# A change to a kernel

A Trainium2 kernel in raw Bass. Each change is traced through the code before it is run; then its result is given, and at the end why.

## The inputs

From the reference program:

~~~python
kernel_name = 'mk_lm_tower_d1_tok_ids512_r4_48e948'
~~~

The reference program's inputs, by name, type and shape:

~~~text
x: int32 [16, 512]
L0_tok_emb_table: float32 [16, 89]
L0_tok_proj_w: float32 [528, 39]
L0_tok_proj_b: float32 [39]
L0_attn_W_qkv: float32 [128, 384]
L0_attn_b_qkv: float32 [384]
L0_attn_W_out: float32 [128, 128]
L0_attn_b_out: float32 [128]
L0_ffn_router_w: float32 [128, 8]
L0_ffn_router_b: float32 [8]
L0_ffn_Wi: float32 [8, 128, 512]
L0_ffn_Wh: float32 [8, 128, 512]
L0_ffn_b: float32 [8, 512]
L0_ffn_Wo: float32 [8, 128, 128]
L0_ffn_bo: float32 [8, 128]
~~~

## The kernel

This version passes the check below. Parts that the changes do not touch are left out, as marked.

~~~python
import concourse.bass as bass
from collections import namedtuple
from concourse import mybir
from contextlib import ExitStack
def lm_tower_kernel(nc, x_ids, frame_ids, emb_table, proj_w, proj_b, w_qkv, b_qkv, w_out, b_out,
                    router_w, router_b, wi, wh, b_lstm, wo, bo,
                    dft, vocab_col, vocab_rows, frame_rows, ident_dram, head_ones, band, parity, expert_m8, out):
    f32, f16, bf16, i32 = mybir.dt.float32, mybir.dt.float16, mybir.dt.bfloat16, mybir.dt.int32
    u16 = mybir.dt.uint16
    ALU = mybir.AluOpType
    ACT = mybir.ActivationFunctionType
    X = mybir.AxisListType.X
    P = 128
    STEPS, SEQ = x_ids.shape
    VOCAB, D_EMB = 16, 89
    D = w_out.shape[0]
    D_ENC = D - D_EMB
    NFFT, NFREQ = dft.shape[0], dft.shape[2]
    NFR = SEQ // NFFT + 1
    HEADS, DH = 8, 16
    NW = 64
    TF = SEQ - NW
    CH = TF // NW
    PAD = 8
    QB = 16
    KB = QB + 2 * PAD
    NBLK = TF // QB
    HB = NBLK // 2
    E = wi.shape[0]
    K = 2
    TILES = SEQ // P
    EPS = 1e-5
    W_SCALE, V_SCALE = 2.0 ** 6, 2.0 ** 8
    UNSCALE = 1.0 / (W_SCALE * V_SCALE)
    I, F, G, O = 0, 1, 2, 3
    ORDER = (I, G, F, O)
    HI, LO = 0, 1
    NG = 4
    Q_SCALE = 2.0 ** 4
    SP_AT = dict(ids=-16, qbd=-3, vz=1, rows=25, wrow=28)
    PE_AT = dict(emb=-10, xT=-6, qkv=-5, summary=-2, window=0, feature=6, values=12, proj=15, projT=16, x2T=19,
                 logits=21, maskT=25)
    ACT_AT = dict(h=-10, xT=-6, qkv=-5, split=-4, summary=0, window=3, pr_hi=7, feature=8, proj=15, x2T=19,
                  choice=21, maskT=25)
    DVE_AT = dict(onehot=-14, moments=-9, xn=-8, pw=-4, q_lo=-4, kv_lo=-3, v_win=-2, w_max=-1, s_max=1, s_sub=2, w_sum=3,
                  w_out=4, s_sum=5, s_norm=6, f_max=7, p_lo=8, p_T=9, f_sum=10, f_part=10, attn=13,
                  moments2=16, xn2=17, x_lo=20, choice1=21, choice2=21, weights=22)
    EARLY = 16
    LAG = 16
    MASKS_AT = 26
    YT_AT, YBACK_AT, YADD_AT = 5, 6, 7
    WT0 = 64
    XM_AT = 30
    ENC0 = 32
    ctx = ExitStack()
    with ctx:
        def sb(name, shape, dt=f32):
            return ctx.enter_context(nc.sbuf_tensor(name, shape, dt))
        def pb(name, shape, dt=f32):
            return ctx.enter_context(nc.psum_tensor(name, shape, dt))
        def sem(name):
            return ctx.enter_context(nc.semaphore(name))
        wi_sb = sb("wi_sb", [P, E, 2, 4 * P], f16)
        wh_sb = sb("wh_sb", [P, E, 4 * P])
        wo_sb = sb("wo_sb", [P, E, P])
        bias_sb = sb("bias_sb", [P, E, 4])
        C = sb("C", [P, E, K * SEQ])
        H = sb("H", [P, E, K * SEQ])
# ... lines 69 to 75 left out
        roww = sb("roww", [P, 2, SEQ])
        z32 = sb("z32", [P, SEQ])
        rows = sb("rows", [P, SEQ])
        table = sb("table", [ENC0 + NFR, D])
# ... lines 80 to 106 left out
        state0 = sb("state0", [P, 3, E])
        yT_sb = attn[:, :]
        wqkv_sb = sb("wqkv_sb", [P, 3 * D])
        bqkv_sb = sb("bqkv_sb", [P, 3])
        wout_sb = sb("wout_sb", [P, D])
        rw_sb = sb("rw_sb", [P, E])
        rb_sb = sb("rb_sb", [P, E])
        bo_sb = sb("bo_sb", [P, D])
        bout_sb = sb("bout_sb", [P, 1])
        ident = sb("ident", [P, P])
        identb = sb("identb", [P, P], bf16)
        hones = sb("hones", [P, P])
        band_sb = sb("band_sb", [P, KB], f32)
# ... lines 120 to 125 left out
        gates = pb("gates", [P, 2, K * SEQ])
        yp = pb("yp", [P, SEQ])
        FB = pb("FB", [P, SEQ])
        FA = pb("FA", [P, 2, SEQ])
        Place = namedtuple("Place", "rows table h_sb stats mv veps rstd xn xnT qT kw kf vw vf prod ids ew red red2 red3 oW diag diag16 vwin pr prT vwj vp vp16 khl wred attn x32 lg m4 mkw mk_sel mk_swap mw mrow wT qz pr16 prT16 FA FB")
        def place(FA, FB, rows, table, h_sb, stats, mv, veps, rstd, xn, xnT, qT, kw, kf, vw, vf, prod, ew, red, red2, red3, oW,
                  diag, vwin, pr, wred, attn, m4):
# ... lines 133 to 135 left out
            lg = pr[:, 0:8 * TILES * E].rearrange("p (i t e) -> p i t e", i=8, t=TILES)
            mkw = pr[:, 256:256 + TILES * (WT0 + E)].rearrange("p (t e) -> p t e", t=TILES)
            mk_sel, mk_swap = mkw[:, :, 0:E], mkw[:, :, E:2 * E]
            mw = mkw[:, :, WT0:WT0 + E]
            mrow = ew[0:K * E, 0:SEQ // 2].bitcast(f16)
            wT = rows[WT0:WT0 + E, :]
            qz = pr[:, :].bitcast(f16).rearrange("p (j c q v) -> p j c q v", j=NBLK, c=2, v=2)
            pr16, prT16 = pair16(pr[:, :], NBLK * KB), pair16(prT[:, :], NBLK * KB)
# ... lines 144 to 148 left out
            diag16 = diag[:, :, :, :].rearrange("p j g d -> p (j g d)").bitcast(f16) \
                .rearrange("p (j m v) -> p j m v", j=NBLK, v=2)
            return Place(rows, table, h_sb, stats, mv, veps, rstd, xn, xnT, qT, kw, kf, vw, vf, prod, ids, ew, red, red2, red3, oW, diag, diag16, vwin, pr, prT, vwj, vp, vp16, khl, wred, attn, x32, lg, m4, mkw, mk_sel, mk_swap, mw, mrow, wT, qz, pr16, prT16, FA, FB)
        tokens = lambda ap: ap.rearrange("p (t d) -> p t d", t=TILES)
        small, few = C[:, 5, 0:SEQ], C[:, 6, 0:SEQ]
        rows0, table0 = Cx[:, 0:SEQ], Cx[0:ENC0 + NFR, SEQ:SEQ + D]
        diag0_flat = wh_sb[:, :, :].rearrange("p e n -> p (e n)")[:, 0:NBLK * NG * 2 * DH]
        kf0, vf0 = H[:, 3, 0:TF + 2 * PAD], H[:, 4, 0:TF + 2 * PAD]
        places = [
            place(gates[:, 0, :].rearrange("p (r n) -> p r n", r=2), gates[:, 1, 0:SEQ], rows0, table0, tokens(C[:, 4, 0:SEQ]),
                  few[:, 0:6 * TILES].rearrange("p (t a) -> p t a", t=TILES),
# ... lines 160 to 170 left out
        def gate_at(gate, e):
            return {I: e % 2, G: 2 + e % 2, F: 4, O: 5}[gate]
        TANH_C = gate_at(F, 0)
        NBJ = STEPS * NFR
# ... lines 175 to 177 left out
        VH, GP = VOCAB // 2, 64
# ... lines 179 to 189 left out
        SC = 384
        NSC = VH * NBJ // SC
        sq = [tmp[0:NP2, 0:2, b * SEQ:b * SEQ + SC] for b in range(2)]
        enc_dram = nc.dram_tensor("enc_scratch", (NBJ, D_ENC), f32, kind="Internal").ap()
        mask_dram = nc.dram_tensor("mask_scratch", (STEPS, K * E, SEQ), f16, kind="Internal").ap()
        mw_dram = nc.dram_tensor("mw_scratch", (STEPS, E, SEQ), f32, kind="Internal").ap()
# ... lines 196 to 237 left out
        s_row_in = [sem("s_row_in0"), sem("s_row_in1")]
        s_z = sem("s_z")
        s_wohalf = sem("s_wohalf")
        s_y = sem("s_y")
        s_yT = sem("s_yT")
        s_yback = sem("s_yback")
        s_yadd = sem("s_yadd")
        s_out = sem("s_out")
        names = """ids enc onehot emb hsb bnst bnag veps rstd xn xnTp xnT qp kp vp q k v qbd vwin vz
            pw sw mw dw ew rw iw ow owr ow_c pf sf mf df ef rf if_ uf S mS dS eS rS iS prT O of0
            khi vhi qhi qlo klo vlo pn phi plo cf attn projT projS proj h2 bnst2 bnag2 veps2 rstd2 xn2 x2p xhi x32 xlo lgp lg m1 eq1 ix1 im1 k1 l2 m2
            eq2 ix2 im2 k2 dd ed sd w0 w1 wa wb sel ne sw_ mwc mwp mrow wT mout wout ybo"""
        S = {n: sem("f_" + n) for n in names.split()}
        def is_zero(b):
            return isinstance(b, int) and b == 0
        def is_one(b):
            return isinstance(b, int) and b == 1
        def run_front(front, t, s):
            if s == -1:
                front(t, 0)
                if t - LAG >= -EARLY:
                    front(t - LAG, 1)
                return
            if s == 0 and t < LAG:
                front(t + NG * E - LAG, 1)
            if 0 < s < STEPS - 1:
                front(t, s + 1)
            if s + 2 < STEPS and t >= NG * E - EARLY:
                front(t - NG * E, s + 2)
        def run_steps(step):
            for s in range(STEPS):
                step(s, s % 2, s == 0, s == STEPS - 1)
        def gates_to(s, e, g):
            if s == 0:
                return e * (NG - 1) + (g + 1 if g < 2 else NG - 1)
            return E * (NG - 1) + ((s - 1) * E + e) * NG + g + 1
        def width(s):
            return SEQ if s in (0, STEPS - 1) else K * SEQ
        def copies_to(s, e):
            n, full = (s - 1) * E + e + 1, (STEPS - 2) * E
            return 16 * (K * min(n, full) + max(0, n - full))
        def row(ap):
            return ap.rearrange("(a n) -> a n", a=1)
        def col(ap):
            return ap.rearrange("(n a) -> n a", a=1)
        consts = [
            (wqkv_sb[:, :], w_qkv), (bqkv_sb[:, :], b_qkv), (wout_sb[:, :], w_out),
            (rw_sb[:, :], router_w), (rb_sb[:, :], row(router_b).to_broadcast([P, E])), (bo_sb[WT0:WT0 + E, :], bo),
            (bout_sb[:, :], col(b_out)), (ident[:, :], ident_dram), (hones[:, :], head_ones), (band_sb[:, :], band),
            (par_sb[:, :], parity), (m8_sb[:, :], expert_m8), (vcol[:, :], vocab_col),
            (bias_sb[:, :, :], b_lstm),
# ... lines 289 to 292 left out
        def _(sp):
            def load(dst, src, s):
                sp.dma_start(dst, src).then_inc(s, 16)
# ... lines 296 to 302 left out
            for dst, src in consts:
                load(dst, src, s_const)
            load(places[0].ids, x_ids[0:1, :].to_broadcast([VOCAB, SEQ]), S["ids"])
            load(wi_st.rearrange("p a (b n) -> p (a b) n", b=2), wi.rearrange("e i n -> i e n"), s_wi_load)
            sp.wait_ge(s_enc_sb, 2)
# ... lines 308 to 311 left out
            load(table[0:ENC0 + NFR, :], emb_table, s_wo_load)
            load(wo_sb[:, :, :], wo.rearrange("e i n -> i e n"), s_wo_load)
            sp.wait_ge(s_enc_out, 32)
            def front(t, b):
                B = places[min(b, 1)]
                if t == SP_AT["ids"] and b:
                    sp_ids(b)
                if t == SP_AT["qbd"]:
                    sp.wait_ge(S["qlo"], b + 1)
                    if b >= 2:
                        sp.wait_ge(S["O"], b)
                    else:
                        sp.wait_ge(s_zero, b + 1)
                        if b:
# ... lines 326 to 342 left out
                if t == SP_AT["wrow"]:
                    sp.wait_ge(S["wT"], b + 1)
                    if b:
                        sp.wait_ge(S["wout"], 16 * b)
                    load(mw_dram[b, :, :], B.wT, S["wout"])
            def sp_ids(b):
                B = places[min(b, 1)]
# ... lines 350 to 356 left out
                sp.wait_ge(s_enc_out, 32)
                load(B.ids, x_ids[bass.ds(b, 1), :].to_broadcast([VOCAB, SEQ]), S["ids"])
                load(B.table[ENC0:ENC0 + NFR, D_EMB:D],
                     enc_dram.rearrange("(b j) o -> b j o", j=NFR)[bass.ds(b, 1), :, :].rearrange("a j o -> (a j) o"),
                     S["enc"])
            def mask_in(s, e):
# ... lines 363 to 372 left out
                sp.dma_start(masks[:, e % 2, :, :], src.rearrange("(a k) t -> a k t", a=1)
                             .to_broadcast([P, K, SEQ])).then_inc(s_mask_in[e % 2], 16)
            def rows_in(s, e):
                if e == 0:
                    sp.wait_ge(S["wout"], (s + 1) * 16)
                n = s * E + e
                if n >= 2:
                    sp.wait_ge(s_z, n - 1)
                sp.dma_start(roww[:, e % 2, :], mw_dram[s, e:e + 1, :].to_broadcast([P, SEQ])) \
                    .then_inc(s_row_in[e % 2], 16)
            def copy_c(s, e):
                n = (s - 1) * E + e
                sp.wait_ge(s_c, n + 1)
                if n:
                    sp.wait_ge(s_c_swap, n)
                if s == 1:
                    sp.wait_ge(s_fill, 2 * E)
                    sp.wait_ge(S["ybo"], 1)
                    sp.wait_ge(S["wout"], 16)
                for k in range(width(s) // SEQ):
                    sp.dma_start(Cx[:, k * SEQ:(k + 1) * SEQ], C[:, e, (1 - k) * SEQ:(2 - k) * SEQ]).then_inc(s_c_copy, 16)
            def copy_h(s, e):
                n = (s - 1) * E + e
                sp.wait_ge(s_h, n + 1)
                if n:
                    sp.wait_ge(s_h_swap, n)
                if s == 1:
                    sp.wait_ge(s_fill, 2 * E)
                for k in range(width(s) // SEQ):
                    sp.dma_start(Hx[:, k * SEQ:(k + 1) * SEQ], H[:, e, (1 - k) * SEQ:(2 - k) * SEQ]).then_inc(s_h_copy, 16)
            def store(s, par):
                sp.wait_ge(s_yadd, s + 1)
                sp.wait_ge(s_enc_out, 32)
                sp.dma_start(out[bass.ds(s, 1), :, :].rearrange("a (t p) d -> p (a t) d", p=P),
                             h2[:, par, :, :]).then_inc(s_out, 16)
            def store_halves():
                s, n = STEPS - 1, TILES // 2
                for r in range(2):
                    sp.wait_ge(s_yadd, s + 1 + r)
                    sp.dma_start(out[s, r * n * P:(r + 1) * n * P, :].rearrange("(t p) d -> p t d", p=P),
                                 h2[:, s % 2, r * n:(r + 1) * n, :]).then_inc(s_out, 16)
            def step(s, par, first, last):
                for t in range(NG * E):
                    e, g = t // NG, t % NG
                    if t == 9 and not first:
                        store(s - 1, 1 - par)
                    run_front(front, t, s)
                    if g == 0 and e < E - 1 and not first:
                        copy_c(s, e + 1)
                    elif g == 0 and e == E - 1 and not last:
                        copy_c(s + 1, 0)
                    if g == 1 and e < E - 2:
                        mask_in(s, e + 2)
                    if g == 2 and e < E - 2 and not first:
                        copy_h(s, e + 2)
                    elif g == 2 and e >= E - 2 and not last:
                        copy_h(s + 1, e + 2 - E)
                    if t in (MASKS_AT, MASKS_AT + 1) and not last:
                        mask_in(s + 1, t - MASKS_AT)
                    if g == 3 and e < E - 1:
                        rows_in(s, e + 1)
                    elif g == 3 and not last:
                        rows_in(s + 1, 0)
# ... lines 436 to 444 left out
            store_halves()
            sp.wait_ge(s_out, 16 * (STEPS + 1))
        @block.tensor
        def _(pe):
            mm = nc.tensor.matmul
            def keep_busy(n):
                for _ in range(n):
                    mm(yp[:, :], zeros[:, 0:P], zeros[:, 0:SEQ], start=True, stop=True)
            zeros = xnT[:, :].bitcast(f16)
            pe.wait_ge(s_warm, 1)
            keep_busy(9)
            pe.wait_ge(s_dft_lo, 1)
            for c in range(NSC):
# ... lines 458 to 460 left out
                for r in range(2):
                    for g in range(2):
                        at = GP if g == 0 else 0
                        for v in (HI, LO):
                            last = mm(gates[0:NP2, c % 2, r * SEQ:r * SEQ + SC], dftz[:, v, r, at:at + NP2],
                                      onehot64[:, g * VH * NBJ + c * SC:g * VH * NBJ + (c + 1) * SC],
                                      start=(g == 0 and v == HI), stop=(g == 1 and v == LO))
# ... lines 468 to 471 left out
            for v in range(VH):
                last = mm(FA[0:D_ENC, 0, 0:NBJ], pw_sb[:, v * D_ENC:(v + 1) * D_ENC], mag[:, v * NBJ:(v + 1) * NBJ],
                          start=(v == 0), stop=(v == VH - 1))
            last.then_inc(s_encT, 1)
            pe.wait_ge(s_const, 16 * len(consts))
            pe.wait_ge(s_encT_sb, 1)
            for (c0, n, at) in ((0, P, 0), (P, NBJ - P, 64)):
                last = nc.tensor.transpose(FA[0:n, 1, at:at + D_ENC], encT[:, c0:c0 + n], ident[0:D_ENC, 0:D_ENC])
            last.then_inc(s_enc, 1)
            def front(t, b):
                B = places[min(b, 1)]
                b1 = b + 1
                if t == PE_AT["emb"]:
# ... lines 485 to 490 left out
                    for i in range(TILES):
                        last = mm(B.FA[:, 0, i * D:(i + 1) * D], B.rows[0:ENC0 + NFR, i * P:(i + 1) * P], B.table[:, :],
                                  start=True, stop=True)
                    last.then_inc(S["emb"], 1)
                if t == PE_AT["xT"]:
                    pe.wait_ge(S["xn"], b1)
                    pe.wait_ge(S["hsb"], b1)
                    for i in range(TILES):
                        last = nc.tensor.transpose(B.FA[:, 0, i * P:(i + 1) * P], B.xn[:, i, :], ident[:, :])
                    last.then_inc(S["xnTp"], 1)
                if t == PE_AT["qkv"]:
                    pe.wait_ge(S["xnT"], b1)
                    if b >= 2:
                        pe.wait_ge(S["mrow"], b)
                        pe.wait_ge(S["wT"], b)
                    for j, dst, s in ((0, B.FA[:, 0, :], "qp"), (1, B.FA[:, 1, :], "kp"), (2, B.FB[:, :], "vp")):
                        mm(dst, wqkv_sb[:, j * D:(j + 1) * D], B.xnT[:, :], start=True, stop=True).then_inc(S[s], 1)
                if t == PE_AT["summary"]:
                    pe.wait_ge(S["pw"], b1)
                    pe.wait_ge(S["v"], b1)
                    mm(B.FB[:, :], hones[:, :], B.prod[:, :], start=True, stop=True).then_inc(S["sw"], 1)
                if t == PE_AT["window"]:
                    pe.wait_ge(S["qbd"], 64 * b1)
                    pe.wait_ge(S["klo"], b1)
                    for r in range(2):
                        mm(B.FA[:, r, 0:HB * KB], identb[:, :],
                           bandb[:, :].rearrange("p (a k) -> p a k", a=1).to_broadcast([P, HB, KB]),
                           start=True, stop=False, skip_group_check=True)
                        for jj in range(HB):
                            j = r * HB + jj
                            for qv, kv in ((HI, HI), (HI, LO), (LO, HI)):
                                last = mm(B.FA[:, r, jj * KB:(jj + 1) * KB], B.diag16[:, j, :, qv],
                                          B.khl[:, kv, j * QB:j * QB + KB], start=False,
                                          stop=(jj == HB - 1 and qv == LO), skip_group_check=True)
                    last.then_inc(S["S"], 1)
                if t == PE_AT["feature"]:
                    pe.wait_ge(S["pf"], b1)
                    mm(B.FB[:, 0:TF], hones[:, :], B.prod[:, 0:TF], start=True, stop=True).then_inc(S["sf"], 1)
                if t == PE_AT["values"]:
                    pe.wait_ge(S["prT"], b1)
                    pe.wait_ge(S["vz"], 64 * b1)
                    for j in range(NBLK):
                        for vv, pv in ((HI, HI), (HI, LO), (LO, HI)):
                            last = mm(B.FA[:, j // HB, (j % HB) * KB:(j % HB + 1) * KB], B.diag16[:, j, :, vv],
                                      B.prT16[:, j * KB:(j + 1) * KB, pv], start=(vv == HI and pv == HI), stop=(vv == LO))
                    last.then_inc(S["O"], 1)
                if t == PE_AT["proj"]:
                    pe.wait_ge(S["attn"], b1)
                    mm(B.FA[:, 1, :], wout_sb[:, :], B.attn[:, :], start=True, stop=True).then_inc(S["projT"], 1)
                if t == PE_AT["projT"]:
                    pe.wait_ge(S["projS"], b1)
                    for i in range(TILES):
                        last = nc.tensor.transpose(B.FB[:, i * D:(i + 1) * D], B.xnT[:, i * P:(i + 1) * P], ident[:, :])
                    last.then_inc(S["proj"], 1)
                if t == PE_AT["x2T"]:
                    pe.wait_ge(S["xn2"], b1)
                    for i in range(TILES):
                        last = nc.tensor.transpose(B.FB[:, i * P:(i + 1) * P], B.xn[:, i, :], ident[:, :])
                    last.then_inc(S["x2p"], 1)
                if t == PE_AT["logits"]:
                    pe.wait_ge(S["x32"], b1)
                    pe.wait_ge(S["attn"], b1)
                    for i in range(TILES):
                        last = mm(B.FA[:, 1, i * E:(i + 1) * E], B.x32[:, i * P:(i + 1) * P], rw_sb[:, :], start=True, stop=True)
                    last.then_inc(S["lgp"], 1)
                if t == PE_AT["maskT"]:
                    pe.wait_ge(S["mwc"], b1)
                    pe.wait_ge(S["xlo"], b1)
                    for i in range(TILES):
                        last = nc.tensor.transpose(B.FB[0:WT0 + E, i * P:(i + 1) * P], B.mkw[:, i, :], ident[:, :])
                    last.then_inc(S["mwp"], 1)
            def unit_gate(s, e, g, first):
                gate = ORDER[g]
                n = gates_to(s, e, g)
                slot = (n - 1) % 2
                if n > 2:
                    pe.wait_ge(s_tanh, n - 2)
                if g == 0:
                    pe.wait_ge(s_xm, s * E + e + 1)
                    if not first:
                        pe.wait_ge(s_h_swap, s * E + e - E + 1)
                rows_of = slice(gate * P, (gate + 1) * P)
                fed, other = gates[:, slot, 0:SEQ], gates[:, slot, SEQ:2 * SEQ]
                for wpart, vpart in ((HI, HI), (HI, LO), (LO, HI)):
                    last = mm(fed, wi_sb[:, e, wpart, rows_of], xm[:, e % 2, vpart, :],
                              start=(wpart == HI and vpart == HI), stop=(first and wpart == LO))
                if not first:
                    last = mm(fed, wh_sb[:, e, rows_of], H[:, e, 0:SEQ], start=False, stop=True)
                if width(s) > SEQ:
                    last = mm(other, wh_sb[:, e, rows_of], H[:, e, SEQ:2 * SEQ], start=True, stop=True)
                last.then_inc(s_gate, 1)
            def unit_y(s, e):
                pe.wait_ge(s_z, s * E + e + 1)
                mm(yp[:, :], wo_sb[:, e, :], z32[:, :], start=False, stop=(e == (E - 3 if s == STEPS - 1 else E - 1))).then_inc(s_y, 1)
            def y_bias(s):
                pe.wait_ge(S["wT"], s + 1)
                if s:
                    pe.wait_ge(s_yadd, s)
                mm(yp[:, :], bo_sb[WT0:WT0 + E, :], places[min(s, 1)].wT, start=True, stop=False).then_inc(S["ybo"], 1)
            y_at = lambda i: FA[:, 2 * i // TILES, i % (TILES // 2) * P:(i % (TILES // 2) + 1) * P]
            def y_rows_zero():
                nil = identb[0:1, P // 2:P].rearrange("p (a k) -> p a k", a=1).to_broadcast([1, TILES, P // 2])
                for r in range(2):
                    mm(FA[:, r, 0:SEQ // 2], identb[0:1, :], nil, start=True, stop=False, skip_group_check=True)
            def y_rows(e, i, w, stop):
                return mm(y_at(i), w[:, i * P:(i + 1) * P], wo_sb[:, e, :],
                          start=False, stop=stop, skip_group_check=True)
            def y_rows_last():
                for r in range(2):
                    pe.wait_ge(s_z, STEPS * E + r)
                    for i in range(r * TILES // 2, (r + 1) * TILES // 2):
                        last = y_rows(E - 1, i, H[:, E - 1, 0:SEQ], i % (TILES // 2) == TILES // 2 - 1)
                    last.then_inc(s_yback, 1)
            def y_back(s):
                pe.wait_ge(s_yT, s + 1)
                for i in range(TILES):
                    last = nc.tensor.transpose(yp[:, i * P:(i + 1) * P], yT_sb[:, i * P:(i + 1) * P], ident[:, :])
                last.then_inc(s_yback, 1)
            def step(s, par, first, last):
                if s == 1:
                    pe.wait_ge(s_wh, 3)
                for t in range(NG * E):
                    e, g = t // NG, t % NG
                    if not first or ORDER[g] != F:
                        unit_gate(s, e, g, first)
                    if g == 1 and e == 2:
                        y_bias(s)
                        unit_y(s, 0)
                    if g == 0 and e > 2:
                        unit_y(s, e - 2)
                    elif g == 0 and e < 2 and not first:
                        unit_y(s - 1, e - 2 + E)
                    if t == YBACK_AT and not first:
                        y_back(s - 1)
                    run_front(front, t, s)
            pe.wait_ge(s_const, 16 * len(consts))
            pe.wait_ge(s_pad, 1)
            pe.wait_ge(s_prep, 3)
            def busy_ones(n):
                for _ in range(n):
                    mm(yp[:, :], identb[:, :], identb[:, :].rearrange("p (a k) -> p a k", a=1)
                       .to_broadcast([P, TILES, P]), start=True, stop=True)
            BUSY = {PE_AT["emb"]: 14, PE_AT["qkv"]: 3, PE_AT["summary"]: 18, PE_AT["window"]: 19,
                    PE_AT["feature"]: 12, PE_AT["values"]: 3, PE_AT["projT"]: 15, PE_AT["logits"]: 11,
                    PE_AT["maskT"]: 11, PE_AT["emb"] + NG * E: 13}
            busy_ones(5)
            for t in range(-EARLY, NG * E):
                run_front(front, t, -1)
                busy_ones(BUSY.get(t, 0))
            pe.wait_ge(s_wlo, 3)
            pe.wait_ge(s_wohalf, 1)
            run_steps(step)
            y_rows_zero()
            pe.wait_ge(s_z, STEPS * E - 1)
            for i in range(TILES):
                y_rows(E - 2, i, z32, False)
            pe.wait_ge(s_yT, STEPS)
            for i in range(TILES):
                mm(y_at(i), yT_sb[:, i * P:(i + 1) * P], ident[:, :],
                   start=False, stop=False, skip_group_check=True)
            y_rows_last()
        @block.scalar
        def _(act):
            A = nc.scalar.activation
            act.dma_start(dft_sb, dft.rearrange("n c f -> n (c f)")).then_inc(s_dft_in, 16)
            act.wait_ge(s_pad, 1)
            A(red[:, 0:1], kf[:, 0:1], ACT.Sqrt)
            act.wait_ge(s_dft_in, 16)
            act.wait_ge(s_dz, 1)
            A(dftz[:, HI, :, GP:NP2], dft_sb.rearrange("n (r f) -> n r f", r=2), ACT.Copy, scale=V_SCALE).then_inc(s_dft_hi, 1)
            for c in range(NSC):
                act.wait_ge(s_dft, 2 * c + 2)
                if c >= 2:
                    act.wait_ge(s_msq, c - 1)
                for r in range(2):
                    A(sq[c % 2][:, r, :], gates[0:NP2, c % 2, r * SEQ:r * SEQ + SC], ACT.Square,
                      scale=1.0 / V_SCALE).then_inc(s_sq, 1)
            act.wait_ge(s_msq, NSC)
            A(mag, mag, ACT.Sqrt).then_inc(s_mag, 1)
            def front(t, b):
                B = places[min(b, 1)]
                b1 = b + 1
                if t == ACT_AT["h"]:
                    act.wait_ge(S["emb"], b1)
                    if b >= 2:
                        act.wait_ge(S["h2"], b)
                    A(B.h_sb[:, :, :].rearrange("p t d -> p (t d)"), B.FA[:, 0, :], ACT.Copy).then_inc(S["hsb"], 1)
                if t == ACT_AT["xT"]:
                    act.wait_ge(S["xnTp"], b1)
                    A(B.xnT[:, :], B.FA[:, 0, :], ACT.Copy).then_inc(S["xnT"], 1)
                if t == ACT_AT["qkv"]:
                    act.wait_ge(s_prep, 3)
                    act.wait_ge(S["qp"], b1)
                    if b >= 2:
                        act.wait_ge(S["S"], b)
                    A(B.qT[:, :], B.FA[:, 0, :], ACT.Identity, bias=bqkv_sb[:, 0:1], scale=DH ** -0.5).then_inc(S["q"], 1)
                    act.wait_ge(S["q"], b1)
                    if b >= 2:
                        act.wait_ge(S["mwp"], b)
                    for c in range(2):
                        last = A(B.qz[:, :, c, :, HI], B.qT[:, NW:SEQ].rearrange("p (j q) -> p j q", q=QB), ACT.Copy,
                                 scale=parq[:, c:c + 1])
                    last.then_inc(S["qhi"], 1)
                    act.wait_ge(S["kp"], b1)
                    A(B.kw[:, :], B.FA[:, 1, 0:NW], ACT.Identity, bias=bqkv_sb[:, 1:2])
                    A(B.kf[:, PAD:PAD + TF], B.FA[:, 1, NW:SEQ], ACT.Identity, bias=bqkv_sb[:, 1:2]).then_inc(S["k"], 1)
                    act.wait_ge(S["vp"], b1)
                    A(B.vw[:, :], B.FB[:, 0:NW], ACT.Identity, bias=bqkv_sb[:, 2:3])
                    A(B.vf[:, PAD:PAD + TF], B.FB[:, NW:SEQ], ACT.Identity, bias=bqkv_sb[:, 2:3]).then_inc(S["v"], 1)
                if t == ACT_AT["split"]:
# ... lines 701 to 706 left out
                if t == ACT_AT["summary"]:
                    act.wait_ge(S["dw"], b1)
                    A(B.ew[:, :], B.prod[:, :], ACT.Exp).then_inc(S["ew"], 1)
                if t == ACT_AT["window"]:
                    act.wait_ge(S["dS"], b1)
                    A(B.pr[:, :], B.pr[:, :], ACT.Exp, scale=1.0 / (Q_SCALE * Q_SCALE)).then_inc(S["eS"], 1)
                if t == ACT_AT["pr_hi"]:
                    act.wait_ge(S["pn"], b1)
                    A(B.pr16[:, :, HI], B.vwin[:, :], ACT.Copy, scale=V_SCALE).then_inc(S["phi"], 1)
                if t == ACT_AT["feature"]:
                    act.wait_ge(S["df"], b1)
                    A(B.ew[:, 0:TF], B.prod[:, 0:TF], ACT.Exp).then_inc(S["ef"], 1)
                if t == ACT_AT["proj"]:
                    act.wait_ge(S["projT"], b1)
                    A(B.xnT[:, :], B.FA[:, 1, :], ACT.Identity, bias=bout_sb[:, 0:1]).then_inc(S["projS"], 1)
                if t == ACT_AT["x2T"]:
                    act.wait_ge(S["x2p"], b1)
                    A(B.x32[:, :], B.FB[:, :], ACT.Copy).then_inc(S["x32"], 1)
                    A(xs[:, b % 2, HI, :], B.FB[:, :], ACT.Copy, scale=V_SCALE).then_inc(S["xhi"], 1)
                if t == ACT_AT["choice"]:
                    act.wait_ge(S["dd"], b1)
                    A(B.m4[:, 6, :], B.m4[:, 5, :], ACT.Exp).then_inc(S["ed"], 1)
                if t == ACT_AT["maskT"]:
                    act.wait_ge(S["mwp"], b1)
                    if b >= 2:
                        act.wait_ge(S["mout"], 16 * b)
                    A(B.mrow[:, :], B.FB[0:K * E, :], ACT.Copy).then_inc(S["mrow"], 1)
                    if b >= 2:
                        act.wait_ge(S["wout"], 16 * b)
                        act.wait_ge(S["ybo"], b)
                    A(B.wT, B.FB[WT0:WT0 + E, :], ACT.Copy).then_inc(S["wT"], 1)
            def gate_tanh(s, e, g, first):
                gate = ORDER[g]
                n = gates_to(s, e, g)
                act.wait_ge(s_gate, n)
                m = s * E + e
                if gate == F and m >= 1:
                    act.wait_ge(s_h, m)
                elif gate == O and m >= 1:
                    act.wait_ge(s_h, m)
                elif m >= 2:
                    act.wait_ge(s_c, m - 1)
                A(tmp[:, gate_at(gate, e), 0:width(s)], gates[:, (n - 1) % 2, 0:width(s)], ACT.Tanh, bias=bias_sb[:, e, gate:gate + 1],
                  scale=UNSCALE).then_inc(s_tanh, 1)
            def cell_tanh(s, e):
                act.wait_ge(s_c, s * E + e + 1)
                if s == 0 and e:
                    act.wait_ge(s_h, e)
                A(tmp[:, TANH_C, 0:width(s)], C[:, e, 0:width(s)], ACT.Tanh, scale=0.5).then_inc(s_tc, 1)
            def y_out(s):
                act.wait_ge(s_y, (s + 1) * E if s < STEPS - 1 else (s + 1) * E - 2)
                A(yT_sb, yp[:, :], ACT.Copy).then_inc(s_yT, 1)
            def step(s, par, first, last):
                for t in range(NG * E):
                    e, g = t // NG, t % NG
                    if not first or ORDER[g] != F:
                        gate_tanh(s, e, g, first)
                    if t == YT_AT and not first:
                        y_out(s - 1)
                    if last and e == E - 1 and g == 0:
                        y_out(s)
                    if g == 3:
                        cell_tanh(s, e)
                    run_front(front, t, s)
            def split_wi_hi():
                act.wait_ge(s_wi_load, 16)
                v = wi_st.rearrange("p a (b n) -> p (a b) n", b=2)
                for c0, c1, half in ((0, 2, 0.5), (2, 3, 1.0), (3, 4, 0.5)):
                    A(wi_sb[:, :, HI, c0 * P:c1 * P], v[:, :, c0 * P:c1 * P], ACT.Copy,
                      scale=W_SCALE * half).then_inc(s_whi, 1)
            def fill_other(dst, i):
                for e in range(E):
                    A(dst[:, e, SEQ:2 * SEQ], state0[:, i, e:e + 1].to_broadcast([P, SEQ]), ACT.Copy).then_inc(s_fill, 1)
            def scale_wh():
                act.wait_ge(s_wh_load, 16)
                for c0, c1, half in ((0, 2, 0.5), (2, 3, 1.0), (3, 4, 0.5)):
                    A(wh_sb[:, :, c0 * P:c1 * P], wh_sb[:, :, c0 * P:c1 * P], ACT.Copy,
                      scale=W_SCALE * V_SCALE * 0.5 * half).then_inc(s_wh, 1)
            act.wait_ge(s_pw_in, 48)
            act.wait_ge(s_encT, 1)
            A(encT, FA[0:D_ENC, 0, 0:NBJ], ACT.Identity, bias=pbias).then_inc(s_encT_sb, 1)
            act.wait_ge(s_enc, 1)
            A(encA, FA[:, 1, 0:D_ENC], ACT.Copy).then_inc(s_enc_sb, 1)
            A(encB, FA[0:NBJ - P, 1, 64:64 + D_ENC], ACT.Copy).then_inc(s_enc_sb, 1)
            act.wait_ge(s_const, 16 * len(consts))
            for t in range(-EARLY, NG * E):
                run_front(front, t, -1)
                if t == ACT_AT["h"]:
                    split_wi_hi()
                    A(bias_t[:, :, :], bias_sb[:, :, :], ACT.Tanh).then_inc(s_state0, 1)
                if t == ACT_AT["summary"]:
                    act.wait_ge(s_state0, 2)
                    A(state0[:, 1, :], state0[:, 0, :], ACT.Tanh, scale=0.5).then_inc(s_state0, 1)
                if t == ACT_AT["maskT"]:
                    scale_wh()
                if t == ACT_AT["window"]:
                    act.wait_ge(s_wlo, 3)
                    fill_other(C, 0)
                if t == ACT_AT["feature"]:
                    act.wait_ge(s_state0, 4)
                    fill_other(H, 2)
            run_steps(step)
        @block.vector
        def _(dve):
            V = nc.vector
            TT, TS, STT = V.tensor_tensor, V.tensor_scalar, V.scalar_tensor_tensor
            V.memset(dftz_flat, 0.0).then_inc(s_dz, 1)
            V.memset(xnT[:, :], 0.0).then_inc(s_warm, 1)
            V.memset(pw_sb[32:GP, :], 0.0).then_inc(s_dz, 1)
            dve.wait_ge(s_stft_in, 32)
            for v0, v1 in ((0, 3), (3, 6), (6, 8)):
                for g in range(2):
                    a, n = g * VH + v0, v1 - v0
                    TT(onehot64[:, a * NBJ:(a + n) * NBJ].rearrange("p (v n) -> p v n", n=NBJ),
                       fid.rearrange("p (a n) -> p a n", a=1).to_broadcast([NFFT, n, NBJ]),
                       vrow[:, a:a + n].rearrange("p (v a) -> p v a", a=1).to_broadcast([NFFT, n, NBJ]),
                       ALU.is_equal).then_inc(s_oh64, 1)
                if v0 == 0:
# ... lines 825 to 830 left out
            dve.wait_ge(s_const, 16 * len(consts))
            V.tensor_copy(identb[:, :], ident[:, :]).then_inc(s_prep, 1)
            V.tensor_copy(bandb[:, :], band_sb[:, :]).then_inc(s_prep, 1)
            TS(bqkv_sb[:, 0:1], bqkv_sb[:, 0:1], DH ** -0.5, None, ALU.mult)
# ... lines 835 to 837 left out
            def split_wi_lo():
                v = wi_st.rearrange("p a (b n) -> p (a b) n", b=2)
                for n, (c0, c1, half) in enumerate(((0, 2, 0.5), (2, 3, 1.0), (3, 4, 0.5))):
                    dve.wait_ge(s_whi, n + 1)
                    STT(out=wi_sb[:, :, LO, c0 * P:c1 * P], in0=v[:, :, c0 * P:c1 * P], scalar=W_SCALE * half,
                        in1=wi_sb[:, :, HI, c0 * P:c1 * P], op0=ALU.mult, op1=ALU.subtract).then_inc(s_wlo, 1)
            def wait(name, n):
                dve.wait_ge(S[name], n)
            def norm_stats(stats, src, names):
                for i in range(TILES):
                    last = V.bn_stats(stats[:, i, :], src(i))
                last.then_inc(S[names[0]], 1)
                return last
            def c3(ap, n):
                return ap.rearrange("p (n c) -> p n c", n=n)
            def bc(ap, n, c):
                return ap.rearrange("p (n a) -> p n a", a=1).to_broadcast([P, n, c])
            def front(t, b, q):
                B = places[min(b, 1)]
# ... lines 857 to 932 left out
                if t == DVE_AT["s_sub"]:
                    wait("mS", b1)
                    s4 = B.FA[:, :, 0:HB * KB].rearrange("p r (j k) -> p r j k", k=KB)
                    TT(B.pr[:, :].rearrange("p (r j k) -> p r j k", r=2, k=KB), s4,
                       B.wred[:, 0, :].rearrange("p (r j a) -> p r j a", r=2, a=1).to_broadcast([P, 2, HB, KB]),
                       ALU.subtract).then_inc(S["dS"], 1)
                if t == DVE_AT["f_max"]:
# ... lines 940 to 1005 left out
                M = lambda i: B.m4[:, i, :]
                Mb = lambda i: B.m4[:, i, :].rearrange("p (t a) -> p t a", a=1).to_broadcast([P, TILES, E])
                e8 = m8_sb[:, :].rearrange("p (a e) -> p a e", a=1).to_broadcast([P, TILES, E])
                if t == DVE_AT["choice1"]:
                    wait("lgp", b1)
                    TT(L, B.FA[:, 1, 0:TILES * E].rearrange("p (t e) -> p t e", e=E),
                       rb_sb[:, :].rearrange("p (a e) -> p a e", a=1).to_broadcast([P, TILES, E]), ALU.add).then_inc(S["lg"], 1)
                    wait("lg", b1)
                    V.tensor_reduce(M(0), L, axis=X, op=ALU.max).then_inc(S["m1"], 1)
# ... lines 1015 to 1058 left out
            def masked_input(s, e, par, xfirst):
                dve.wait_ge(s_mask_in[e % 2], s * (16 * E // 2) + 16 * (e // 2 + 1))
                if e == 0:
                    dve.wait_ge(S["xlo"], s + 1)
                if not xfirst:
                    n = s * E + e - 2
                    dve.wait_ge(s_gate, gates_to(n // E, n % E, NG - 1))
                mv_ = masks[:, e % 2, 0:1, :].to_broadcast([P, 2, SEQ])
                TT(xm[:, e % 2, :, :], xs[:, par, :, :], mv_, ALU.mult).then_inc(s_xm, 1)
            halves = lambda ap: ap.rearrange("p (k t) -> p k t", t=SEQ)
            def swap_h(s, e):
                dve.wait_ge(s_h_copy, copies_to(s, e))
                w = width(s)
                V.copy_predicated(halves(H[:, e, 0:w]), masks[:, e % 2, 1:2, :].to_broadcast([P, w // SEQ, SEQ]).bitcast(u16),
                                  halves(Hx[:, 0:w])).then_inc(s_h_swap, 1)
            def swap_c(s, e):
                dve.wait_ge(s_c_copy, copies_to(s, e))
                w = width(s)
                V.copy_predicated(halves(C[:, e, 0:w]), masks[:, e % 2, 1:2, :].to_broadcast([P, w // SEQ, SEQ]).bitcast(u16),
                                  halves(Cx[:, 0:w])).then_inc(s_c_swap, 1)
            def hidden(s, e):
                dve.wait_ge(s_tc, s * E + e + 1)
                dve.wait_ge(s_tanh, gates_to(s, e, 3))
                w = width(s)
                STT(out=H[:, e, 0:w], in0=tmp[:, gate_at(O, e), 0:w], scalar=1.0, in1=tmp[:, TANH_C, 0:w],
                    op0=ALU.add, op1=ALU.mult).then_inc(s_h, 1)
            def input_part(s, e, first):
                dve.wait_ge(s_tanh, gates_to(s, e, 1))
                at_i, at_g = tmp[:, gate_at(I, e), 0:width(s)], tmp[:, gate_at(G, e), 0:width(s)]
                if first:
                    STT(out=C[:, e, 0:SEQ], in0=at_i, scalar=1.0, in1=at_g,
                        op0=ALU.add, op1=ALU.mult).then_inc(s_c, 1)
                    return
                STT(out=at_i, in0=at_i, scalar=1.0, in1=at_g,
                    op0=ALU.add, op1=ALU.mult).then_inc(s_u, 1)
            def cell(s, e):
                dve.wait_ge(s_tanh, gates_to(s, e, 2))
                dve.wait_ge(s_c_swap, s * E + e - E + 1)
                w = width(s)
                at_f = tmp[:, gate_at(F, e), 0:w]
                STT(out=at_f, in0=at_f, scalar=1.0, in1=C[:, e, 0:w],
                    op0=ALU.add, op1=ALU.mult).then_inc(s_v, 1)
                dve.wait_ge(s_v, s * E + e - E + 1)
                dve.wait_ge(s_u, s * E + e - E + 1)
                STT(out=C[:, e, 0:w], in0=at_f, scalar=0.5, in1=tmp[:, gate_at(I, e), 0:w],
                    op0=ALU.mult, op1=ALU.add).then_inc(s_c, 1)
            def chosen(s, e):
                n = s * E + e
                dve.wait_ge(s_row_in[e % 2], 16 * (s * (E // 2) + e // 2 + 1))
                dve.wait_ge(s_h, n + 1)
                if n:
                    dve.wait_ge(s_y, n)
                TT(z32[:, :], H[:, e, 0:SEQ], roww[:, e % 2, :], ALU.mult).then_inc(s_z, 1)
            def chosen_last():
                s, e = STEPS - 1, E - 1
                half = [slice(r * SEQ // 2, (r + 1) * SEQ // 2) for r in range(2)]
                dve.wait_ge(s_row_in[e % 2], 16 * (s * (E // 2) + e // 2 + 1))
                dve.wait_ge(s_tanh, gates_to(s, e, 3))
                for r in range(2):
                    STT(out=H[:, e, half[r]], in0=tmp[:, gate_at(O, e), half[r]], scalar=1.0, in1=roww[:, e % 2, half[r]],
                        op0=ALU.add, op1=ALU.mult).then_inc(s_h, 1)
                    if r == 0:
                        dve.wait_ge(s_tc, STEPS * E)
                    dve.wait_ge(s_h, STEPS * E + r)
                    TT(H[:, e, half[r]], H[:, e, half[r]], tmp[:, TANH_C, half[r]], ALU.mult).then_inc(s_z, 1)
            def add_rows():
                s, n = STEPS - 1, TILES // 2
                for r in range(2):
                    dve.wait_ge(s_yback, s + 1 + r)
                    flat = h2[:, s % 2, r * n:(r + 1) * n, :].rearrange("p t d -> p (t d)")
                    TT(flat, flat, FA[:, r, 0:n * P], ALU.add).then_inc(s_yadd, 1)
            def add_y(s, par):
                dve.wait_ge(s_yback, s + 1)
                dve.wait_ge(S["h2"], s + 1)
                flat = h2[:, par, :, :].rearrange("p t d -> p (t d)")
                TT(flat, flat, yp[:, :], ALU.add).then_inc(s_yadd, 1)
            def step(s, par, first, last):
                for t in range(NG * E):
                    e, g = t // NG, t % NG
                    if g == 0 and e:
                        hidden(s, e - 1)
                    elif g == 0 and not first:
                        hidden(s - 1, E - 1)
                    if g == 1 and e < E - 1:
                        masked_input(s, e + 1, par, first and e == 0)
                    if g == 1 and e < E - 1 and not first:
                        swap_h(s, e + 1)
                    if t == XM_AT and not last:
                        masked_input(s + 1, 0, 1 - par, False)
                        swap_h(s + 1, 0)
                    if t == YADD_AT and not first:
                        add_y(s - 1, 1 - par)
                    if g == 3 and e < E - 1 and not first:
                        swap_c(s, e + 1)
                    elif g == 3 and e == E - 1 and not last:
                        swap_c(s + 1, 0)
                    if g == 2 and e:
                        chosen(s, e - 1)
                    elif g == 2 and not first:
                        chosen(s - 1, E - 1)
                    run_front(lambda u, b: front(u, b, b % 2), t, s)
                    if g == 1:
                        input_part(s, e, first)
                    if g == 2 and not first:
                        cell(s, e)
            dve.wait_ge(s_pad, 1)
            V.memset(lab[:, :, :], 0.0)
            for t in range(-EARLY, NG * E):
# ... lines 1167 to 1176 left out
                if t == DVE_AT["moments2"]:
                    dve.wait_ge(s_wo_load, 48)
                    TS(wo_sb[:, :, :], wo_sb[:, :, :], 0.5, None, ALU.mult).then_inc(s_wohalf, 1)
            masked_input(0, 0, 0, True)
            run_steps(step)
            chosen_last()
            add_rows()
        @block.gpsimd
        def _(pool):
            G_ = nc.gpsimd
            for side in (kf0, vf0):
                G_.memset(side[:, 0:PAD], 0.0)
                G_.memset(side[:, PAD + TF:], 0.0)
            G_.memset(kf[:, 0:PAD], 0.0)
            G_.memset(kf[:, PAD + TF:], 0.0)
            G_.memset(vf[:, 0:PAD], 0.0)
            G_.memset(vf[:, PAD + TF:], 0.0)
            G_.memset(mhalf[:, :], -0.5).then_inc(s_pad, 1)
            pool.wait_ge(s_msq, NSC)
            G_.memset(diag0_flat, 0.0).then_inc(s_zero, 1)
            pool.wait_ge(s_dft, 2 * NSC)
            pool.wait_ge(s_enc, 1)
            pool.wait_ge(S["onehot"], 1)
            G_.memset(diag_flat, 0.0).then_inc(s_zero, 1)
            def front(t, b):
                B = places[min(b, 1)]
                b1 = b + 1
                for at, ve, rs in (("moments", "veps", "rstd"), ("moments2", "veps2", "rstd2")):
                    if t == DVE_AT[at]:
                        pool.wait_ge(S[ve], b1)
                        G_.tensor_tensor(B.rstd[:, :], B.veps[:, :], mhalf[:, :], ALU.pow).then_inc(S[rs], 1)
            def step(s, par, first, last):
                for t in range(NG * E):
                    run_front(front, t, s)
            pool.wait_ge(s_zero, 2)
            for t in range(-EARLY, NG * E):
                run_front(front, t, -1)
            run_steps(step)
def kernel(**inputs):
# ... lines 1216 to 1220 left out
    STEPS, SEQ = ids.shape
    NFFT, VOCAB, ENC0, D_EMB, D = 64, 16, 32, 89, 128
    NFR, NFREQ, P, DH, PAD, QB, E = SEQ // NFFT + 1, NFFT // 2 + 1, 128, 16, 8, 16, 8
    pos = np.arange(NFR)[None, :] * NFFT + np.arange(NFFT)[:, None] - NFFT // 2
    pos = np.abs(pos)
    pos = np.where(pos > SEQ - 1, 2 * (SEQ - 1) - pos, pos)
    frames = np.ascontiguousarray(ids[:, pos].transpose(1, 0, 2).reshape(NFFT, STEPS * NFR))
    n = np.arange(NFFT)
    window = 0.5 - 0.5 * np.cos(2.0 * np.pi * n / NFFT)
# ... lines 1230 to 1238 left out
    data = {
# ... lines 1240 to 1248 left out
        "vocab_rows": np.tile(np.arange(VOCAB, dtype=np.float32), (NFFT, 1)),
        "frame_rows": frame_rows,
        "ident": np.eye(P, dtype=np.float32),
        "head_ones": (head[:, None] == head[None, :]).astype(np.float32),
        "band": np.where(inside, 0.0, -1.0e30).astype(np.float32),
        "parity": (np.stack([head % 2 == 0, head % 2 == 1], axis=1) * 2.0 ** -12).astype(np.float32),
        "expert_m8": np.tile(np.arange(E, dtype=np.float32) - E, (P, 1)),
    }
    nc = bacc.Bacc("TRN2", target_bir_lowering=False, num_devices=1)
    arrays, args = {}, []
    for name, a in data.items():
        a = np.ascontiguousarray(a)
        arrays["in_" + name] = a
        args.append(nc.dram_tensor("in_" + name, a.shape, mb.dt.from_np(a.dtype), kind="ExternalInput").ap())
    args.append(nc.dram_tensor("out_dram", (STEPS, SEQ, D), mb.dt.float32, kind="ExternalOutput").ap())
    lm_tower_kernel(nc, *args)
    r = run(nc, [arrays], core_ids=[0])
    return r.results[0]["out_dram"]
~~~

## The check

Each version is built for the chip and then run in the instruction-level simulator with its race detector on. The run must end, and the outputs must be finite and agree with the reference within bounds. A version can fail by a data race, a semaphore race, a deadlock, NaN or inf, wrong values, a read of memory that it has not written, or a refusal by the build. The simulator fills memory that was never written with NaN and refuses most reads of bytes that still belong to an earlier tile.

## Change 1, to the kernel above

~~~diff
--- before.py
+++ after.py
@@ -581,17 +581,29 @@
                 last.then_inc(s_gate, 1)
             def unit_y(s, e):
                 pe.wait_ge(s_z, s * E + e + 1)
-                mm(yp[:, :], wo_sb[:, e, :], z32[:, :], start=False, stop=(e == (E - 3 if s == STEPS - 1 else E - 1))).then_inc(s_y, 1)
+                if s == STEPS - 1:
+                    for i in range(TILES):
+                        last = y_rows(e, i, z32, False)
+                    last.then_inc(s_y, 1)
+                    return
+                mm(yp[:, :], wo_sb[:, e, :], z32[:, :], start=False, stop=(e == E - 1)).then_inc(s_y, 1)
             def y_bias(s):
                 pe.wait_ge(S["wT"], s + 1)
+                if s == STEPS - 1:
+                    y_rows_zero()
+                    for i in range(TILES):
+                        last = mm(y_at(i), places[1].wT[:, i * P:(i + 1) * P], bo_sb[WT0:WT0 + E, :],
+                                  start=False, stop=False, skip_group_check=True)
+                    last.then_inc(S["ybo"], 1)
+                    return
                 if s:
                     pe.wait_ge(s_yadd, s)
                 mm(yp[:, :], bo_sb[WT0:WT0 + E, :], places[min(s, 1)].wT, start=True, stop=False).then_inc(S["ybo"], 1)
             y_at = lambda i: FA[:, 2 * i // TILES, i % (TILES // 2) * P:(i % (TILES // 2) + 1) * P]
             def y_rows_zero():
-                nil = identb[0:1, P // 2:P].rearrange("p (a k) -> p a k", a=1).to_broadcast([1, TILES, P // 2])
+                nil = identb[WT0:WT0 + 1, 0:P // 2].rearrange("p (a k) -> p a k", a=1).to_broadcast([1, TILES, P // 2])
                 for r in range(2):
-                    mm(FA[:, r, 0:SEQ // 2], identb[0:1, :], nil, start=True, stop=False, skip_group_check=True)
+                    mm(FA[:, r, 0:SEQ // 2], identb[WT0:WT0 + 1, :], nil, start=True, stop=False, skip_group_check=True)
             def y_rows(e, i, w, stop):
                 return mm(y_at(i), w[:, i * P:(i + 1) * P], wo_sb[:, e, :],
                           start=False, stop=stop, skip_group_check=True)
@@ -640,14 +652,7 @@
             pe.wait_ge(s_wlo, 3)
             pe.wait_ge(s_wohalf, 1)
             run_steps(step)
-            y_rows_zero()
-            pe.wait_ge(s_z, STEPS * E - 1)
-            for i in range(TILES):
-                y_rows(E - 2, i, z32, False)
-            pe.wait_ge(s_yT, STEPS)
-            for i in range(TILES):
-                mm(y_at(i), yT_sb[:, i * P:(i + 1) * P], ident[:, :],
-                   start=False, stop=False, skip_group_check=True)
+            unit_y(STEPS - 1, E - 2)
             y_rows_last()
         @block.scalar
         def _(act):
@@ -754,7 +759,7 @@
                     act.wait_ge(s_h, e)
                 A(tmp[:, TANH_C, 0:width(s)], C[:, e, 0:width(s)], ACT.Tanh, scale=0.5).then_inc(s_tc, 1)
             def y_out(s):
-                act.wait_ge(s_y, (s + 1) * E if s < STEPS - 1 else (s + 1) * E - 2)
+                act.wait_ge(s_y, (s + 1) * E)
                 A(yT_sb, yp[:, :], ACT.Copy).then_inc(s_yT, 1)
             def step(s, par, first, last):
                 for t in range(NG * E):
@@ -763,8 +768,6 @@
                         gate_tanh(s, e, g, first)
                     if t == YT_AT and not first:
                         y_out(s - 1)
-                    if last and e == E - 1 and g == 0:
-                        y_out(s)
                     if g == 3:
                         cell_tanh(s, e)
                     run_front(front, t, s)
~~~

### Trace

1. The diff, hunk by hunk.
- `unit_y`: for s = STEPS-1 it runs `y_rows(e, i, z32, False)` into `y_at(i)` (FA) instead of `yp`; `s_y` rises once per call; the other steps stop at `e == E - 1`.
- `y_bias`: for the last step it calls `y_rows_zero()` and four matmuls of `places[1].wT` by `bo_sb[64:72]` into FA, increments `S["ybo"]`, and returns before the `s_yadd` wait.
- `y_rows_zero`: both operands move from partition 0 to partition 64 of `identb`.
- PE tail: the old block, with its `s_z` and `s_yT` waits, becomes `unit_y(STEPS - 1, E - 2)`.
- `y_out`: always waits `s_y >= (s + 1) * E`.
- ACT `step`: the call `y_out(s)` of the last step is removed.

2. Numbers. E = 8, NG = 4, TILES = 4, SEQ = 512. Write L = STEPS-1. `FA` is [128, 2, 512] fp32, two banks. `y_at(i)` gives `FA[:,0,0:128]`, `FA[:,0,128:256]`, `FA[:,1,0:128]`, `FA[:,1,128:256]`. `yp` has its own bank. No allocation is added.

3. PE order in step L. At t=0 and t=4 come `unit_y(L-1, 6)` and `unit_y(L-1, 7)`, still into `yp`, the second with stop. At t=6 comes `y_back(L-1)`. At t=9 come `y_bias(L)` and `unit_y(L, 0)`. At t=12, 16, 20, 24, 28 come experts 1 to 5. The tail runs expert 6, then `y_rows_last` runs expert 7. Each expert is added once.

4. Is FA free at t=9 of step L? `run_front` calls `front(t, s+1)` only for `0 < s < STEPS - 1` and `front(.., s+2)` only for `s + 2 < STEPS`, so step L has no front. The last front, b = L, ends in step L-1. Its final FA accesses are the PE logits write to `FA[:,1,0:32]`, the DVE read in `choice1`, the ACT read of `FA[:,1]` in `proj`, and the DVE reads around `attn` (unprinted). `place` is partly left out, so the binding of `places[1].FA` is not seen; FA is the worst case. The new writer waits `S["wT"] >= L+1`. That increment comes from ACT after `wait_ge(S["mwp"], b1)`. `mwp` comes from PE transposes after `S["mwc"]`. PE also waited earlier on `attn`, `projS` and `xn2` for b = L, which closes the `proj` read and the attention reads that feed `attn`. For `choice1`, DVE executes `wait("lg", b1)` directly after the FA read, and `mwc` follows `m1` in the names and the routing, at `weights=22` or before `maskT=25`; its increment line is left out. A printed chain exists too: `unit_y(L-1, 7)` at t=4 waits `s_z >= 8L`, raised by `chosen(L-1, 7)` at DVE t=2 of step L, after DVE's `wait("lg", L+1)` in step L-1. The read completed before PE reaches t=9.

5. The skipped wait `pe.wait_ge(s_yadd, s)` guarded `yp` against `add_y(s-1)`. In step L nothing writes `yp` after `y_back(L-1)`, so `add_y(L-1)` at DVE t=7 reads `yp` without a writer, while PE writes FA banks. The wait is not needed.

6. The zero matmul. lhsT `identb[64:65, :]` is [1, 128], with a single one at column 64. `nil` is `identb[64, 0:64]`, all zero, broadcast to 4 × 64 = 256 columns. The output `FA[:, r, 0:256]` is zero over 128 partitions. Both operands start at partition 64. The Trainium skill, TensorE page, requires the row tile position to match the operands' start partition at 0, 32, 64 or 96, and 64 is allowed. `identb` is written by the `tensor_copy` behind `pe.wait_ge(s_prep, 3)`.

7. Accumulation bits. The Trainium skill, PSUM page, states that a starting matmul clears the written bits of its bank over the quadrants written and sets them on its own columns. Columns 0:256 of each bank are set by the zero write, and every later matmul there has `start=False`, so all add. Starts between t=9 and the tail go to `gates` only; `busy_ones` is finished. Stops come from `y_rows_last` at i=1 and i=3, one per bank.

8. The bias matmul. lhsT is `wT[:, i*128:(i+1)*128]`, partitions 64..71, [8, 128] fp32. rhs is `bo_sb[64:72, :]`, [8, 128] fp32. The output [token, d] is the sum over e of weight times bias, the transpose of the old `yp` term, and it matches `y_rows`, which gives [token, d] from `z32[:, tokens]` and `wo_sb[:, e, :]`. `add_rows` adds `FA[:, r, 0:256]` to `h2` laid out as `p (t d)`, tiles 2r and 2r+1. `wT` for b = L is complete by `S["wT"] >= L+1`, and no later front rewrites `rows`; the concurrent SP store only reads it. `S["ybo"]` keeps its count of one per step.

9. Can two row tiles write one bank at once? The same PSUM page warns that writes from different row tiles into one bank need software ordering. The zero and bias matmuls now both sit on the row tile at 64. The next writer, `y_rows(0, 0, ...)`, uses all 128 rows, which overlap that row tile rather than forming a disjoint tile that runs beside it, and the TensorE page states that matmuls start and end in program order. The last bias matmul writes bank 1 and the first expert matmul writes bank 0. No semaphore orders them. How a K=1 and a K=8 matmul at row 64 are sized as tiles the Trainium skill does not say; both start on the same row group. No conflict follows from the printed lines.

10. `z32` handshake. `unit_y(L, e)` waits `s_z >= 8L+e+1` and raises `s_y` to 8L+e+1 on its fourth matmul, which ends last. `chosen(L, e+1)` waits `s_y >= 8L+e+1` before rewriting `z32`. For e=0, `chosen(L,1)` at DVE t=10 needs PE t=9, which needs `chosen(L,0)` at DVE t=6 and gates that DVE fed earlier: the same positions as before, no cycle. `chosen(L,6)` at DVE t=30 waits `s_y >= 8L+6`, from PE t=28. The tail waits `s_z >= 8L+7 = STEPS*E - 1`, the value of the removed wait.

11. Removed waits. `s_yT >= STEPS` goes with the removed identity matmuls and the removed `y_out(L)`; `s_yT` ends at L, and `y_back(L-1)` needs only L. `y_out(s)` now runs for s up to L-1 and waits 8(s+1), reached by `unit_y(s, 7)` at t=4 of the next step. For s = L-1, could a later increment meet 8L? The next `s_y` increment is at t=9 on the same engine, behind `y_back`, which waits on `s_yT`. The extra final increment to 8L+7 has no waiter.

12. Final reads. `add_rows` r=0 waits `s_yback >= L+1`: L increments from `y_back`, then the first from `y_rows_last`. It reads bank 0 while PE writes bank 1; r=1 waits L+2. All earlier FA matmuls end before those increments.

13. Weighing. No fault is certain. The riskiest new access is the FA write at t=9 of the last step, closed by `pe.wait_ge(S["wT"], s + 1)` and the `s_z` wait at t=4. The residual risk is a bank check on the row-64 matmuls followed by full-array matmuls in one accumulation. The version is forecast to pass.

Verdict before the run: it passes the check (chance of passing: 82 in 100).

### Result

The version passed the check. It also gave the right result on a Trainium2 chip.

## Why change 1 passed

A near version failed with a data race:

~~~text
PsumBankConflict: PSUM bank conflict (core 0): PE WRITE(FA) and the earlier PE WRITE(FA) both use PSUM bank 6, partitions 0-31, and nothing orders them: the earlier instruction is PE instruction #5921 and engine PE is only synchronized with PE instructions through #5912. PSUM collision: two Tensor Engine matmuls from different row tiles (stationary operands at SBUF partitions 0 and 64, tiling mode 32x128) write the same PSUM bank quadrant (partitions 0-127 and 0-127) without ordering. The PE array runs different row tiles of one tiling mode concurrently; on trn2 this is NRT error 1004 (PSUM_COLLISION) at 4 or more fp32 columns per matmul and silently wrong sums at 1-2 columns.
[cut]
~~~

From that version to this one:

~~~diff
--- before.py
+++ after.py
@@ -602,7 +602,7 @@
             y_at = lambda i: FA[:, 2 * i // TILES, i % (TILES // 2) * P:(i % (TILES // 2) + 1) * P]
             def y_rows_zero():
-                nil = identb[0:1, P // 2:P].rearrange("p (a k) -> p a k", a=1).to_broadcast([1, TILES, P // 2])
+                nil = identb[WT0:WT0 + 1, 0:P // 2].rearrange("p (a k) -> p a k", a=1).to_broadcast([1, TILES, P // 2])
                 for r in range(2):
-                    mm(FA[:, r, 0:SEQ // 2], identb[0:1, :], nil, start=True, stop=False, skip_group_check=True)
+                    mm(FA[:, r, 0:SEQ // 2], identb[WT0:WT0 + 1, :], nil, start=True, stop=False, skip_group_check=True)
             def y_rows(e, i, w, stop):
                 return mm(y_at(i), w[:, i * P:(i + 1) * P], wo_sb[:, e, :],
~~~

The weakest place is the run of matmuls in `y_bias` for the last step: `y_rows_zero()` writes both FA banks, and the bias matmuls `mm(y_at(i), places[1].wT[...], bo_sb[WT0:WT0 + E, :], ...)` follow into the same banks with no semaphore between them. The bias operands start at partition 64. The lines that keep this right are the two in `y_rows_zero` that take `identb[WT0:WT0 + 1, ...]`, so the zero matmul also sits at partition 64 and shares one row tile with the bias.

The near version kept `identb[0:1, :]`. Its message reports two PE writes to FA in bank 6, with stationary operands at partitions 0 and 64 in tiling mode 32x128: the zero matmul, whose stationary operand is `identb[0:1, :]`, and a bias matmul, whose stationary operand `wT` starts at partition 64. No other printed matmul into FA has a stationary operand at partition 64. The rule comes from the message and from the Trainium skill, PSUM page: different row tiles of one tiling mode run concurrently, and their writes to one bank quadrant need software ordering. The two sources agree.

`identb[0:1, :]` also stood in the original kernel. There the matmuls after it were the 128-row `y_rows`, behind `pe.wait_ge(s_z, STEPS * E - 1)`, and the partition-64 bias went to `yp`. The new `nil` is still zero: row 64 has its one at column 64, outside `0:P // 2`.

The trace in hindsight. Step 9 decided it: it raised the row-tile conflict and closed it because the zero and bias matmuls "both sit on the row tile at 64". The message settles step 9's doubt on tile size: it gives 32x128 for the zero and bias pair. The passes in the simulator and on the chip settle step 13's doubt about row-64 matmuls followed by full-array ones. Step 4 rested partly on left-out lines (the binding of `places[1].FA`, the increment of `mwc`, the `b1` of the DVE front) and closed through the `s_z` chain. The trace never stated what partition 0 would have caused.

To carry over. When a change puts two matmuls with few contraction rows next to each other into one PSUM bank with no semaphore between them, compare the start partitions of their operands. Different row tiles of one tiling mode that write one bank quadrant need ordering, or a move: the operands onto the same row tile, or one of the writes to another bank or quadrant.
